# A change to a kernel

A Trainium2 kernel in raw Bass. Each change is traced through the code before it is run; then its result is given, and at the end why.

## The inputs

From the reference program:

~~~python
kernel_name = 'mk_hybrid_d1_jaxref_r8_e5d653'
~~~

The reference program's inputs, by name, type and shape:

~~~text
L0_attn_a_x: float32 [4, 1024, 128]
L0_attn_a_qkv_w: float32 [384, 128]
L0_attn_a_qkv_b: float32 [384]
L0_attn_a_out_w: float32 [128, 128]
L0_attn_a_out_b: float32 [128]
L0_attn_b_Wq_down: float32 [128, 1024]
L0_attn_b_Wk_down: float32 [128, 1024]
L0_attn_b_Wv_down: float32 [128, 1024]
L0_attn_b_Wq_up_c: float32 [64, 4]
L0_attn_b_Wq_up_e: float32 [64, 4]
L0_attn_b_Wk_up_c: float32 [64, 4]
L0_attn_b_Wk_up_e: float32 [64, 4]
L0_attn_b_Wv_up: float32 [64, 8]
L0_attn_b_Wc: float32 [128, 128]
L0_ffn_W_exp: float32 [128, 512]
L0_ffn_b_exp: float32 [512]
L0_ffn_up_weights: float32 [9, 256, 2, 2]
L0_ffn_up_bias: float32 [512]
L0_ffn_down_weights: float32 [9, 256, 2, 2]
L0_ffn_W_con: float32 [512, 128]
L0_ffn_b_con: float32 [128]
L0_ffn_down_bias: float32 [128]
~~~

## The kernel

This version passes the check below. Parts that the changes do not touch are left out, as marked.

~~~python
from contextlib import ExitStack
import numpy as np
import concourse.bass as bass
from concourse import mybir
P = 128
B = 4
T = 1024
D = 128
H = 16
DH = D // H
HG = 4
G = H // HG
KT = T // P
CH = 512
CT = CH // P
NC = T // CH
HID = 512
HC = HID // P
STAGES = 9
LAT = 64
VW = DH + 1
SPLIT = 3
R_SPLIT = SPLIT * SPLIT * DH
R_BIAS = 3 * KT
R_MAX = R_SPLIT + R_BIAS
R_ALL = R_MAX + SPLIT
LEAD = 16
ROWS_LAG = 6
SIDES = 3
EPS = 1e-5
SCALE = float(np.float32(1.0) / np.sqrt(np.float32(DH)))
BIG = 1e30
F32 = mybir.dt.float32
BF16 = mybir.dt.bfloat16
ALU = mybir.AluOpType
ACT = mybir.ActivationFunctionType
AX_X = mybir.AxisListType.X
# ... lines 38 to 52 left out
def build(nc, x, out, wqkv, bqk, bv, wout_a, bout, ident, identb, alibi_q, alibi_k, dist, mask,
# ... lines 54 to 56 left out
    with ctx:
        def sb(name, shape, dt=F32):
            return ctx.enter_context(nc.sbuf_tensor(name, shape, dt))
        def sem(name):
            return ctx.enter_context(nc.semaphore(name))
        def sems(name, n):
            return [sem(f"{name}{i}") for i in range(n)]
        def dram(name, shape, dt):
            return nc.dram_tensor(name, shape, dt, kind="Internal").ap()
        X = sb("X", [P, B * KT, D])
        O = sb("O", [P, B * KT, D])
        V = sb("V", [P, B, KT, H * VW])
        QA = sb("QA", [R_ALL, G, HG, T], BF16)
        KA = sb("KA", [R_ALL, G, HG, T], BF16)
        VR = sb("VR", [P, G, KT, HG * VW])
        DIST = sb("DIST", [P, H, P], BF16)
        MASK = sb("MASK", [P, 2, P], BF16)
        IDB = sb("IDB", [P, P], BF16)
        ID = sb("ID", [P, P])
        MX = sb("MX", [P, 2, HG * KT, NC])
        NM = sb("NM", [P, 3, HG * KT])
        MP = sb("MP", [P, 2, SPLIT, HG * KT], BF16)
        MT = sb("MT", [SPLIT * HG * KT, G, P], BF16)
        OT = sb("OT", [P, NC, CH])
        RD = sb("RD", [P, 2, CT * HG])
        WQKV = sb("WQKV", [P, 3, D])
        BQK = sb("BQK", [P, 2])
        BV = sb("BV", [P, D])
        WOUT = sb("WOUT", [P, 2, D])
        BOUT = sb("BOUT", [P, D])
        WB = sb("WB", [P, 5, D])
        UP = sb("UP", [P, 5, DH])
        SIGN = sb("SIGN", [P, DH])
        BD = sb("BD", [P, 5, 2, DH])
        COS = sb("COS", [P, T])
        SIN = sb("SIN", [P, T])
        WUP = sb("WUP", [P, HID])
        BUP = sb("BUP", [P, HC])
        UPB = sb("UPB", [P, HC])
        WDNT = sb("WDNT", [P, HID])
        WDN = sb("WDN", [P, HC, D])
        BEFF = sb("BEFF", [1, HID])
        FB = sb("FB", [P, 2, D])
        HALF = sb("HALF", [P, CT])
        CHAIN = 10 * CH
        WORK = sb("WORK", [P, 2 * CHAIN])
        SPL = sb("SPL", [P, 2, 2, SPLIT, CH], BF16)
        STATS = sb("STATS", [P, 2, CT, 6])
        MV = sb("MV", [P, 2, CT, 2])
        VE = sb("VE", [P, 2, CT])
        RS = sb("RS", [P, 2, CT])
        def work(j, at, n=1):
            return WORK[:, j * CHAIN + at * CH:j * CHAIN + (at + n) * CH]
        xn = [work(j, 0) for j in range(2)]
        xt = [work(j, 1) for j in range(2)]
        os_ = [work(j, 2) for j in range(2)]
        ott = [work(j, 3) for j in range(2)]
        gel = [work(j, 4, HC) for j in range(2)]
        q32 = [work(j, 8) for j in range(2)]
        rot = [work(j, 9) for j in range(2)]
        rest = xn
        PR = WORK[:, 0:4 * 2 * CH].rearrange("p (s h q) -> p s h q", s=4, h=2)
        DOWN = O[:, 0:3 * 8, :].rearrange("p (k j) c -> p k j c", k=3)
        at = 8 * CH
        WST = WORK[:, at:at + 4 * CH].rearrange("p (b w) -> p b w", b=2)
        TMP = WORK[:, at + 4 * CH:at + 6 * CH].rearrange("p (b w) -> p b w", b=4)
        YW = WORK[:, at + 6 * CH:at + 8 * CH].rearrange("p (b w) -> p b w", b=2)
        YB = WORK[:, at + 8 * CH:at + 10 * CH].rearrange("p (b w) -> p b w", b=2)
        YC = WORK[:, at + 10 * CH:at + 12 * CH].rearrange("p (b w) -> p b w", b=2)
        PS = ctx.enter_context(nc.psum_tensor("PS", [P, 8, CH], F32))
        SM_BANK, OT_BANK = 4, 7
        qs = [dram(f"qs{i}", [B, SPLIT, DH, H, T], BF16) for i in range(2)]
        ks = [dram(f"ks{i}", [B, SPLIT, DH, H, T], BF16) for i in range(2)]
# ... lines 130 to 139 left out
        out_sem = sem("out_sem")
        block = ctx.enter_context(nc.Block())
        ENGINES = 5
        X_LOADS = B + 4
# ... lines 144 to 149 left out
        class Chunks:
            def __init__(self, name, layer, attended, ffn, project):
                self.layer, self.attended, self.ffn, self.project = layer, attended, ffn, project
                self.norms = 1 + (1 if attended and project is not None else 0)
                self.turns = self.norms + (1 if attended else 0)
                self.wides = (HC if ffn else 0) + (0 if project is None else (2 if project == 0 else 4))
                self.rows = (1 if attended else 0) + (1 if ffn else 0) + (0 if project is None else 1)
                self.split = 4 if project == 0 else 5
                self.o_copied = sems(f"{name}_o_copied", 2)
                self.x_biased = sems(f"{name}_x_biased", 2)
                self.x_added = sems(f"{name}_x_added", 2)
                self.stats_done = sems(f"{name}_stats_done", 2)
                self.mv_done = sems(f"{name}_mv_done", 2)
                self.var_ready = sems(f"{name}_var_ready", 2)
                self.rstd_ready = sems(f"{name}_rstd_ready", 2)
                self.xn_ready = sems(f"{name}_xn_ready", 2)
                self.turn_full = sems(f"{name}_turn_full", 2)
                self.turn_free = sems(f"{name}_turn_free", 2)
                self.row_full = sems(f"{name}_row_full", 2)
                self.row_free = sems(f"{name}_row_free", 2)
                self.wide_full = sems(f"{name}_wide_full", 2)
                self.wide_free = sems(f"{name}_wide_free", 2)
                self.split_step = sems(f"{name}_split_step", 2)
                self.stored = sems(f"{name}_stored", 2)
        CA = Chunks("pa", 0, False, False, 0)
        CB = Chunks("pb", 0, True, True, 1)
        CC = Chunks("pc", 1, True, True, None)
        def bank(j, i):
            return PS[:, 4 * j + i, :]
        def tile0(it, j):
            return it * KT + j * CT
        def chunks_pe(pe, c):
# ... lines 182 to 186 left out
            def normed(it, j, i, k):
                pe.wait_ge(c.xn_ready[j], it * c.norms + (k + 1))
                turn(it, j, i, xn[j])
            def wide(it, j, n, lhs):
                pe.wait_ge(c.wide_free[j], it * c.wides + (n + 1))
                pe.matmul(bank(j, 2 + n % 2), lhs, xt[j], start=True, stop=True).then_inc(c.wide_full[j], 1)
            def row_bank(it, j, n):
                pe.wait_ge(c.row_free[j], it * c.rows + (n + 1))
            for j in range(2):
                pe.sem_inc(c.row_full[j], 1)
            with pe.Fori(0, B) as it:
                turns = 0
                if c.attended:
                    for j in range(2):
                        pe.wait_ge(c.o_copied[j], it + 1)
                        turn(it, j, 0, os_[j])
                    for j in range(2):
                        pe.wait_ge(c.turn_free[j], it * c.turns + 2)
                        row_bank(it, j, 0)
                        for t in range(CT):
                            mm = pe.matmul(bank(j, 1)[:, t * P:(t + 1) * P], ott[j][:, t * P:(t + 1) * P],
                                           WOUT[:, c.layer, :], start=True, stop=True)
                        mm.then_inc(c.row_full[j], 1)
                    turns = 1
                for j in range(2):
                    normed(it, j, turns, 0)
                for j in range(2):
                    pe.wait_ge(c.turn_free[j], it * c.turns + (turns + 2))
                turns += 1
                if c.ffn:
                    for n in range(HC):
                        for j in range(2):
                            wide(it, j, n, WUP[:, n * P:(n + 1) * P])
                    for j in range(2):
                        row_bank(it, j, 1)
                        pe.wait_ge(c.wide_free[j], it * c.wides + (HC + 2))
                        for t in range(CT):
                            for n in range(HC):
                                mm = pe.matmul(bank(j, 1)[:, t * P:(t + 1) * P],
                                               gel[j][:, n * CH + t * P:n * CH + (t + 1) * P],
                                               WDN[:, n, :], start=(n == 0), stop=(n == HC - 1))
                        mm.then_inc(c.row_full[j], 1)
                    if c.project is not None:
                        for j in range(2):
                            normed(it, j, turns, 1)
                        for j in range(2):
                            pe.wait_ge(c.turn_free[j], it * c.turns + (turns + 2))
                if c.project is not None:
                    first = HC if c.ffn else 0
                    for j in range(2):
                        for k in range(c.wides - first):
                            wide(it, j, first + k, WQKV[:, k, :] if c.project == 0 else WB[:, k, :])
                    for j in range(2):
                        row_bank(it, j, c.rows - 1)
                        for t in range(CT):
                            mm = pe.matmul(bank(j, 1)[:, t * P:(t + 1) * P], xt[j][:, t * P:(t + 1) * P],
                                           WQKV[:, 2, :] if c.project == 0 else WB[:, 4, :],
                                           start=True, stop=True)
                        mm.then_inc(c.row_full[j], 1)
        def chunks_act(act, c):
            def turn(it, j, i, dst):
                act.wait_ge(c.turn_full[j], it * c.turns + (i + 1))
                act.wait_ge(c.row_full[j], it * c.rows + 1)
                nc.scalar.copy(dst, bank(j, 0)).then_inc(c.turn_free[j], 1)
            for j in range(2):
                act.sem_inc(c.turn_free[j], 1)
                act.sem_inc(c.wide_free[j], 2)
            with act.Fori(0, B) as it:
                turns = 0
                if c.attended:
                    for j in range(2):
                        turn(it, j, 0, ott[j])
                    turns = 1
                for j in range(2):
                    turn(it, j, turns, xt[j])
                if c.ffn:
                    for n in range(HC):
                        for j in range(2):
                            act.wait_ge(c.wide_full[j], it * c.wides + (n + 1))
                            if n == 0:
                                act.wait_ge(c.row_full[j], it * c.rows + 2)
                            nc.scalar.activation(gel[j][:, n * CH:(n + 1) * CH], bank(j, 2 + n % 2), ACT.Gelu,
                                                 bias=BUP[:, n:n + 1]).then_inc(c.wide_free[j], 1)
                    if c.project is not None:
                        for j in range(2):
                            turn(it, j, turns + 1, xt[j])
        def chunks_pool(pool, c):
            with pool.Fori(0, B) as it:
                if c.attended:
                    for j in range(2):
                        wait_apart(pool, c.turn_free[j], it * c.turns + 1)
                        nc.gpsimd.tensor_copy(os_[j].rearrange("p (t d) -> p t d", t=CT),
                                              O[:, bass.ds(tile0(it, j), CT), :]).then_inc(c.o_copied[j], 1)
                        if c.layer == 0:
                            xs = X[:, bass.ds(tile0(it, j), CT), :]
                            nc.gpsimd.tensor_tensor(xs, xs, BOUT[:, :].unsqueeze(1).broadcast_to([P, CT, D]),
                                                    ALU.add).then_inc(c.x_biased[j], 1)
                for k in range(c.norms):
                    for j in range(2):
                        pool.wait_ge(c.var_ready[j], it * c.norms + (k + 1))
                        nc.gpsimd.tensor_tensor(RS[:, j, :], VE[:, j, :], HALF[:, :],
                                                ALU.pow).then_inc(c.rstd_ready[j], 1)
        def chunks_dve(dve, c):
            def xs(it, j):
                return X[:, bass.ds(tile0(it, j), CT), :]
            def four(ap):
                return ap.rearrange("p (t d) -> p t d", t=CT)
            def add(it, j, n, k):
                dve.wait_ge(c.row_full[j], it * c.rows + (n + 2))
                if n == 0 and c.layer == 0:
                    dve.wait_ge(c.x_biased[j], it + 1)
                nc.vector.tensor_tensor(xs(it, j), four(bank(j, 1)), xs(it, j), ALU.add).then_inc(c.x_added[j], 1)
                dve.wait_ge(c.x_added[j], it * adds + (k + 1))
            def free_row(j):
                dve.sem_inc(c.row_free[j], 1)
            adds = (1 if c.attended else 0) + (2 if c.ffn else 0)
            def stats(it, j, k):
                for t in range(CT):
                    s = nc.vector.bn_stats(STATS[:, j, t, :],
                                           X[:, bass.ds(tile0(it, j) + t, 1), :].rearrange("p a d -> p (a d)"))
# ... lines 307 to 313 left out
            def norm(it, j, i, k):
                dve.wait_ge(c.rstd_ready[j], it * c.norms + (k + 1))
                dve.wait_ge(c.turn_free[j], it * c.turns + (i + 1))
                for t in range(CT):
                    s = nc.vector.tensor_scalar(xn[j][:, t * P:(t + 1) * P],
                                                X[:, bass.ds(tile0(it, j) + t, 1), :].rearrange("p a d -> p (a d)"),
                                                MV[:, j, t, 0:1], RS[:, j, t:t + 1], ALU.subtract, ALU.mult)
                s.then_inc(c.xn_ready[j], 1)
            def ffn_bias(it, j, k):
                dve.wait_ge(c.xn_ready[j], it * c.norms + 1)
                nc.vector.tensor_tensor(xs(it, j), xs(it, j),
                                        FB[:, 0, :].unsqueeze(1).broadcast_to([P, CT, D]), ALU.add)\
                    .then_inc(c.x_added[j], 1)
                dve.wait_ge(c.x_added[j], it * adds + (k + 1))
            def project(it, j, first):
                step = it * 2 * c.split
                dve.wait_ge(c.stored[j], it * 32 + 1)
                for qk in range(2):
                    scale = SCALE if qk == 0 else 1.0
                    s0 = qk * c.split
                    if c.project == 0:
                        n = first + qk
                        dve.wait_ge(c.wide_full[j], it * c.wides + (n + 1))
                        nc.vector.tensor_scalar(q32[j], bank(j, 2 + n % 2), BQK[:, qk:qk + 1], scale,
                                                ALU.add, ALU.mult).then_inc(c.wide_free[j], 1)
                        dve.wait_ge(c.wide_free[j], it * c.wides + (n + 3))
                    else:
                        cols = slice(j * CH, (j + 1) * CH)
                        for i, (dst, table) in enumerate(((rest[j], COS), (rot[j], SIN))):
                            n = first + 2 * qk + i
                            dve.wait_ge(c.wide_full[j], it * c.wides + (n + 1))
                            nc.vector.scalar_tensor_tensor(out=dst, in0=bank(j, 2 + n % 2), scalar=scale,
                                                           in1=table[:, cols], op0=ALU.mult,
                                                           op1=ALU.mult).then_inc(c.wide_free[j], 1)
                        dve.wait_ge(c.wide_free[j], it * c.wides + (n + 3))
                        nc.vector.tensor_tensor(q32[j], rest[j], rot[j], ALU.add).then_inc(c.split_step[j], 1)
                        s0 += 1
                        dve.wait_ge(c.split_step[j], step + s0)
                    for k, (dst, a, b) in enumerate(((SPL[:, j, qk, 0, :], q32[j], None),
                                                     (rest[j], q32[j], SPL[:, j, qk, 0, :]),
                                                     (SPL[:, j, qk, 1, :], rest[j], None),
                                                     (SPL[:, j, qk, 2, :], rest[j], SPL[:, j, qk, 1, :]))):
                        if b is None:
                            s = nc.vector.tensor_copy(dst, a)
                        else:
                            s = nc.vector.tensor_tensor(dst, a, b, ALU.subtract)
                        s.then_inc(c.split_step[j], 1)
                        s0 += 1
                        dve.wait_ge(c.split_step[j], step + s0)
            def values(it, j):
                n = c.rows - 1
                dve.wait_ge(c.row_full[j], it * c.rows + (n + 2))
                for t in range(CT):
                    dst = V[:, bass.ds(it, 1), j * CT + t, :].rearrange("p a (h w) -> p (a h) w", h=H)[:, :, 0:DH]
                    src = bank(j, 1)[:, t * P:(t + 1) * P].rearrange("p (h d) -> p h d", h=H)
                    if c.project == 0:
                        s = nc.vector.tensor_tensor(dst, src, BV[:, :].rearrange("p (h d) -> p h d", h=H), ALU.add)
                    else:
                        s = nc.vector.tensor_copy(dst, src)
                s.then_inc(c.row_free[j], 1)
            for j in range(2):
                dve.sem_inc(c.row_free[j], 1)
            with dve.Fori(0, B) as it:
                turns, k = 0, 0
                if c.attended:
                    for j in range(2):
                        add(it, j, 0, 0)
                        free_row(j)
                        stats(it, j, 0)
                    turns, k = 1, 1
                else:
                    for j in range(2):
                        stats(it, j, 0)
                for j in range(2):
                    norm(it, j, turns, 0)
                if c.ffn:
                    for j in range(2):
                        ffn_bias(it, j, 1)
                        add(it, j, 1, 2)
                        free_row(j)
                        if c.project is not None:
                            stats(it, j, 1)
                    if c.project is not None:
                        for j in range(2):
                            norm(it, j, turns + 1, 1)
                if c.project is not None:
                    for j in range(2):
                        project(it, j, HC if c.ffn else 0)
                    for j in range(2):
                        values(it, j)
        def chunks_sp(sp, c):
            if c.project is not None:
                for j in range(2):
                    sp.sem_inc(c.stored[j], 1)
            with sp.Fori(0, B) as it:
                for j in range(2):
                    if c.project is None:
                        sp.wait_ge(c.x_added[j], it * 3 + 3)
                        sp.dma_start(out[bass.ds(it, 1), j * CH:(j + 1) * CH, :]
                                     .rearrange("a (t p) d -> p (a t) d", p=P),
                                     X[:, bass.ds(tile0(it, j), CT), :]).then_inc(out_sem, 16)
                        continue
                    for qk, scratch in enumerate((qs[c.project], ks[c.project])):
                        sp.wait_ge(c.split_step[j], it * 2 * c.split + (qk + 1) * c.split)
                        sp.dma_start(scratch[bass.ds(it, 1), :, :, :, j * CH:(j + 1) * CH]
                                     .rearrange("a s d h t -> (d h) (a s) t"),
                                     SPL[:, j, qk, :, :]).then_inc(c.stored[j], 16)
# ... lines 421 to 423 left out
            if c.project is None:
                sp.wait_ge(out_sem, 16 * 2 * B)
# ... lines 426 to 497 left out
        AA, AB = Attention(0), Attention(1)
# ... lines 499 to 613 left out
        def attention_dve(dve, a):
            RCHAIN = 5
# ... lines 616 to 848 left out
        def _(pe):
# ... lines 850 to 852 left out
            pe.wait_ge(CA.row_free[0], B * CA.rows + 1)
# ... lines 854 to 902 left out
def kernel(**inputs):
# ... lines 904 to 939 left out
    args = {k[3:]: nc.dram_tensor(k, v.shape, mybir.dt.from_np(v.dtype), kind="ExternalInput").ap()
            for k, v in arrays.items()}
    out = nc.dram_tensor("out", (B, T, D), F32, kind="ExternalOutput").ap()
# ... lines 943 to 946 left out
~~~

## The check

Each version is built for the chip and then run in the instruction-level simulator with its race detector on. The run must end, and the outputs must be finite and agree with the reference within bounds. A version can fail by a data race, a semaphore race, a deadlock, NaN or inf, wrong values, a read of memory that it has not written, or a refusal by the build. The simulator fills memory that was never written with NaN and refuses most reads of bytes that still belong to an earlier tile. The race detector takes semaphore waits and drains, with what follows from them, as order. Queue order serves between TensorE's matmuls and transposes, except in the row-tile case below; on another engine it does not order a compute instruction's write after an earlier compute instruction's read, whatever the distance. It also counts as data races, when nothing orders them, two engines on one PSUM bank and 32-partition quadrant, reads included; two matmuls from different row tiles of one tiling mode into one bank and quadrant; and two Pool instructions in which different Q7 cores both read or both write the same 16 partitions, the cores being counted from each operand's start partition. A wait on an engine's compute instruction covers its earlier compute instructions. Most reads of SBUF or PSUM bytes last written under another tensor's name are refused, padding included.

## Change 1, to the kernel above

~~~diff
--- before.py
+++ after.py
@@ -100,6 +100,7 @@
         HALF = sb("HALF", [P, CT])
         CHAIN = 10 * CH
         WORK = sb("WORK", [P, 2 * CHAIN])
+        ROT = WDNT
         SPL = sb("SPL", [P, 2, 2, SPLIT, CH], BF16)
         STATS = sb("STATS", [P, 2, CT, 6])
         MV = sb("MV", [P, 2, CT, 2])
@@ -113,8 +114,7 @@
         ott = [work(j, 3) for j in range(2)]
         gel = [work(j, 4, HC) for j in range(2)]
         q32 = [work(j, 8) for j in range(2)]
-        rot = [work(j, 9) for j in range(2)]
-        rest = xn
+        rest = [work(j, 9) for j in range(2)]
         PR = WORK[:, 0:4 * 2 * CH].rearrange("p (s h q) -> p s h q", s=4, h=2)
         DOWN = O[:, 0:3 * 8, :].rearrange("p (k j) c -> p k j c", k=3)
         at = 8 * CH
@@ -150,160 +150,212 @@
         class Chunks:
             def __init__(self, name, layer, attended, ffn, project):
                 self.layer, self.attended, self.ffn, self.project = layer, attended, ffn, project
-                self.norms = 1 + (1 if attended and project is not None else 0)
-                self.turns = self.norms + (1 if attended else 0)
-                self.wides = (HC if ffn else 0) + (0 if project is None else (2 if project == 0 else 4))
-                self.rows = (1 if attended else 0) + (1 if ffn else 0) + (0 if project is None else 1)
+                self.norms = 2 if ffn and project is not None else 1
+                self.turns = self.norms + attended
+                self.first_wide = HC if ffn else 0
+                self.projections = (0 if project is None else (2 if project == 0 else 4))
+                self.wides = self.first_wide + self.projections
                 self.split = 4 if project == 0 else 5
-                self.o_copied = sems(f"{name}_o_copied", 2)
-                self.x_biased = sems(f"{name}_x_biased", 2)
-                self.x_added = sems(f"{name}_x_added", 2)
-                self.stats_done = sems(f"{name}_stats_done", 2)
-                self.mv_done = sems(f"{name}_mv_done", 2)
-                self.var_ready = sems(f"{name}_var_ready", 2)
-                self.rstd_ready = sems(f"{name}_rstd_ready", 2)
-                self.xn_ready = sems(f"{name}_xn_ready", 2)
-                self.turn_full = sems(f"{name}_turn_full", 2)
-                self.turn_free = sems(f"{name}_turn_free", 2)
-                self.row_full = sems(f"{name}_row_full", 2)
-                self.row_free = sems(f"{name}_row_free", 2)
-                self.wide_full = sems(f"{name}_wide_full", 2)
-                self.wide_free = sems(f"{name}_wide_free", 2)
-                self.split_step = sems(f"{name}_split_step", 2)
-                self.stored = sems(f"{name}_stored", 2)
-        CA = Chunks("pa", 0, False, False, 0)
-        CB = Chunks("pb", 0, True, True, 1)
-        CC = Chunks("pc", 1, True, True, None)
+                self.lag = 2 if ffn else 1
+                def two(signal, used=True):
+                    return sems(f"{name}_{signal}", 2) if used else None
+                self.o_copied = two("o_copied", attended)
+                self.x_biased = two("x_biased", attended and layer == 0)
+                self.ffn_biased = two("ffn_biased", ffn)
+                self.x_added = two("x_added", attended)
+                self.stats_done = two("stats_done")
+                self.mv_done = two("mv_done")
+                self.var_ready = two("var_ready")
+                self.rstd_ready = two("rstd_ready")
+                self.xn_ready = two("xn_ready")
+                self.turn_full = two("turn_full")
+                self.turn_free = two("turn_free")
+                self.y_full = two("y_full", attended)
+                self.y_used = two("y_used", attended)
+                self.d_full = two("d_full", ffn)
+                self.d_used = two("d_used", ffn)
+                self.v_full = two("v_full", project is not None)
+                self.v_used = two("v_used", project is not None)
+                self.wide_full = two("wide_full")
+                self.gelu_done = two("gelu_done", ffn)
+                self.proj_used = two("proj_used", project is not None)
+                self.split_step = two("split_step", project is not None)
+                self.stored = two("stored", project is not None)
+        CA = Chunks("pa", 0, 0, 0, 0)
+        CB = Chunks("pb", 0, 1, 1, 1)
+        CC = Chunks("pc", 1, 1, 1, None)
+        def slots(e, c, slot):
+            def at(it, k, lag):
+                if isinstance(it, int):
+                    n = NC * it + k - lag
+                    return divmod(n, NC) if 0 <= n < NC * B else None
+                back, j = divmod(k - lag, NC)
+                return (it + back if back else it), j
+            def batch(it):
+                for k in range(NC):
+                    where = (at(it, k, 0), at(it, k, 1) if c.ffn else None,
+                             at(it, k, c.lag) if c.project is not None else None)
+                    if any(w is not None for w in where):
+                        slot(*where)
+            batch(0)
+            with e.Fori(1, B) as it:
+                batch(it)
+            batch(B)
         def bank(j, i):
             return PS[:, 4 * j + i, :]
         def tile0(it, j):
             return it * KT + j * CT
+        def blocks(it, j, n=CT, first=0):
+            at = tile0(it, j) + first
+            return slice(at, at + n) if isinstance(it, int) else bass.ds(at, n)
+        def block_of(it):
+            return slice(it, it + 1) if isinstance(it, int) else bass.ds(it, 1)
         def chunks_pe(pe, c):
             def turn(it, j, i, src):
                 pe.wait_ge(c.turn_free[j], it * c.turns + (i + 1))
                 for t in range(CT):
                     mm = pe.transpose(bank(j, 0)[:, t * P:(t + 1) * P], src[:, t * P:(t + 1) * P], ID[:, :])
                 mm.then_inc(c.turn_full[j], 1)
-            def normed(it, j, i, k):
+            def normed(it, j, k):
                 pe.wait_ge(c.xn_ready[j], it * c.norms + (k + 1))
-                turn(it, j, i, xn[j])
+                turn(it, j, c.attended + k, xn[j])
             def wide(it, j, n, lhs):
-                pe.wait_ge(c.wide_free[j], it * c.wides + (n + 1))
+                m, own = (n - 2, 1) if n >= 2 else (n - 2 + c.wides, 0)
+                if m < c.first_wide:
+                    pe.wait_ge(c.gelu_done[j], it * HC + (own * HC + m + 1))
+                else:
+                    pe.wait_ge(c.proj_used[j], it * c.projections
+                               + (own * c.projections + m - c.first_wide + 1))
                 pe.matmul(bank(j, 2 + n % 2), lhs, xt[j], start=True, stop=True).then_inc(c.wide_full[j], 1)
-            def row_bank(it, j, n):
-                pe.wait_ge(c.row_free[j], it * c.rows + (n + 1))
+            def rows(it, j, src, weights, full):
+                for t in range(CT):
+                    mm = pe.matmul(bank(j, 1)[:, t * P:(t + 1) * P], src[j][:, t * P:(t + 1) * P], weights,
+                                   start=True, stop=True)
+                mm.then_inc(full[j], 1)
+            def slot(first, second, third):
+                if first and c.attended:
+                    it, j = first
+                    pe.wait_ge(c.o_copied[j], it + 1)
+                    turn(it, j, 0, os_[j])
+                if second:
+                    it, j = second
+                    pe.wait_ge(c.turn_free[j], it * c.turns + (c.attended + 2))
+                    for n in range(HC):
+                        wide(it, j, n, WUP[:, n * P:(n + 1) * P])
+                if first and c.attended:
+                    it, j = first
+                    pe.wait_ge(c.turn_free[j], it * c.turns + 2)
+                    pe.wait_ge(c.d_used[j], it + 1)
+                    rows(it, j, ott, WOUT[:, c.layer, :], c.y_full)
+                if second:
+                    it, j = second
+                    if c.v_used is not None:
+                        pe.wait_ge(c.v_used[j], it + 1)
+                    pe.wait_ge(c.y_used[j], it + 2)
+                    pe.wait_ge(c.gelu_done[j], it * HC + 2 * HC)
+                    for t in range(CT):
+                        for n in range(HC):
+                            mm = pe.matmul(bank(j, 1)[:, t * P:(t + 1) * P],
+                                           gel[j][:, n * CH + t * P:n * CH + (t + 1) * P],
+                                           WDN[:, n, :], start=(n == 0), stop=(n == HC - 1))
+                    mm.then_inc(c.d_full[j], 1)
+                if third:
+                    it, j = third
+                    pe.wait_ge(c.turn_free[j], it * c.turns + (c.turns + 1))
+                    for k in range(c.wides - c.first_wide):
+                        wide(it, j, c.first_wide + k, WQKV[:, k, :] if c.project == 0 else WB[:, k, :])
+                    pe.wait_ge(c.v_used[j], it + 1)
+                    if c.ffn:
+                        pe.wait_ge(c.d_used[j], it + 2)
+                        if isinstance(it, int) and it == B - 1:
+                            pe.wait_ge(c.y_used[j], it + 2)
+                        else:
+                            pe.wait_ge(c.y_used[j], it + 3)
+                    rows(it, j, xt, WQKV[:, 2, :] if c.project == 0 else WB[:, 4, :], c.v_full)
+                if first:
+                    normed(*first, 0)
+                if second and c.norms == 2:
+                    normed(*second, 1)
             for j in range(2):
-                pe.sem_inc(c.row_full[j], 1)
-            with pe.Fori(0, B) as it:
-                turns = 0
-                if c.attended:
-                    for j in range(2):
-                        pe.wait_ge(c.o_copied[j], it + 1)
-                        turn(it, j, 0, os_[j])
-                    for j in range(2):
-                        pe.wait_ge(c.turn_free[j], it * c.turns + 2)
-                        row_bank(it, j, 0)
-                        for t in range(CT):
-                            mm = pe.matmul(bank(j, 1)[:, t * P:(t + 1) * P], ott[j][:, t * P:(t + 1) * P],
-                                           WOUT[:, c.layer, :], start=True, stop=True)
-                        mm.then_inc(c.row_full[j], 1)
-                    turns = 1
-                for j in range(2):
-                    normed(it, j, turns, 0)
-                for j in range(2):
-                    pe.wait_ge(c.turn_free[j], it * c.turns + (turns + 2))
-                turns += 1
-                if c.ffn:
+                for s in (c.y_full, c.d_full, c.v_full):
+                    if s is not None:
+                        pe.sem_inc(s[j], 1)
+            slots(pe, c, slot)
+        def chunks_act(act, c):
+            def turn(it, j, i, dst, readers):
+                act.wait_ge(c.turn_full[j], it * c.turns + (i + 1))
+                if readers is not None:
+                    act.wait_ge(readers[j], it + 1)
+                nc.scalar.copy(dst, bank(j, 0)).then_inc(c.turn_free[j], 1)
+            def slot(first, second, third):
+                if first and c.attended:
+                    turn(*first, 0, ott[first[1]], c.y_full)
+                if second:
+                    it, j = second
                     for n in range(HC):
-                        for j in range(2):
-                            wide(it, j, n, WUP[:, n * P:(n + 1) * P])
-                    for j in range(2):
-                        row_bank(it, j, 1)
-                        pe.wait_ge(c.wide_free[j], it * c.wides + (HC + 2))
-                        for t in range(CT):
-                            for n in range(HC):
-                                mm = pe.matmul(bank(j, 1)[:, t * P:(t + 1) * P],
-                                               gel[j][:, n * CH + t * P:n * CH + (t + 1) * P],
-                                               WDN[:, n, :], start=(n == 0), stop=(n == HC - 1))
-                        mm.then_inc(c.row_full[j], 1)
-                    if c.project is not None:
-                        for j in range(2):
-                            normed(it, j, turns, 1)
-                        for j in range(2):
-                            pe.wait_ge(c.turn_free[j], it * c.turns + (turns + 2))
-                if c.project is not None:
-                    first = HC if c.ffn else 0
-                    for j in range(2):
-                        for k in range(c.wides - first):
-                            wide(it, j, first + k, WQKV[:, k, :] if c.project == 0 else WB[:, k, :])
-                    for j in range(2):
-                        row_bank(it, j, c.rows - 1)
-                        for t in range(CT):
-                            mm = pe.matmul(bank(j, 1)[:, t * P:(t + 1) * P], xt[j][:, t * P:(t + 1) * P],
-                                           WQKV[:, 2, :] if c.project == 0 else WB[:, 4, :],
-                                           start=True, stop=True)
-                        mm.then_inc(c.row_full[j], 1)
-        def chunks_act(act, c):
-            def turn(it, j, i, dst):
-                act.wait_ge(c.turn_full[j], it * c.turns + (i + 1))
-                act.wait_ge(c.row_full[j], it * c.rows + 1)
-                nc.scalar.copy(dst, bank(j, 0)).then_inc(c.turn_free[j], 1)
+                        act.wait_ge(c.wide_full[j], it * c.wides + (n + 1))
+                        if n == 0:
+                            act.wait_ge(c.d_full[j], it + 1)
+                        nc.scalar.activation(gel[j][:, n * CH:(n + 1) * CH], bank(j, 2 + n % 2), ACT.Gelu,
+                                             bias=BUP[:, n:n + 1]).then_inc(c.gelu_done[j], 1)
+                if third and c.project == 1:
+                    it, j = third
+                    act.wait_ge(c.v_full[j], it + 2)
+                    nc.scalar.copy(values_of(it, j), bank(j, 1).rearrange("p (t h d) -> p t h d", t=CT, h=H))\
+                        .then_inc(c.v_used[j], 1)
+                if first:
+                    turn(*first, c.attended, xt[first[1]], None if c.project is None else c.v_full)
+                if second and c.norms == 2:
+                    turn(*second, c.attended + 1, xt[second[1]], None)
             for j in range(2):
                 act.sem_inc(c.turn_free[j], 1)
-                act.sem_inc(c.wide_free[j], 2)
-            with act.Fori(0, B) as it:
-                turns = 0
-                if c.attended:
-                    for j in range(2):
-                        turn(it, j, 0, ott[j])
-                    turns = 1
-                for j in range(2):
-                    turn(it, j, turns, xt[j])
                 if c.ffn:
-                    for n in range(HC):
-                        for j in range(2):
-                            act.wait_ge(c.wide_full[j], it * c.wides + (n + 1))
-                            if n == 0:
-                                act.wait_ge(c.row_full[j], it * c.rows + 2)
-                            nc.scalar.activation(gel[j][:, n * CH:(n + 1) * CH], bank(j, 2 + n % 2), ACT.Gelu,
-                                                 bias=BUP[:, n:n + 1]).then_inc(c.wide_free[j], 1)
-                    if c.project is not None:
-                        for j in range(2):
-                            turn(it, j, turns + 1, xt[j])
+                    act.sem_inc(c.gelu_done[j], HC)
+            slots(act, c, slot)
+        def values_of(it, j):
+            return V[:, block_of(it), j * CT:(j + 1) * CT, :]\
+                .rearrange("p a t (h w) -> p (a t) h w", h=H)[:, :, :, 0:DH]
         def chunks_pool(pool, c):
-            with pool.Fori(0, B) as it:
-                if c.attended:
-                    for j in range(2):
-                        wait_apart(pool, c.turn_free[j], it * c.turns + 1)
-                        nc.gpsimd.tensor_copy(os_[j].rearrange("p (t d) -> p t d", t=CT),
-                                              O[:, bass.ds(tile0(it, j), CT), :]).then_inc(c.o_copied[j], 1)
-                        if c.layer == 0:
-                            xs = X[:, bass.ds(tile0(it, j), CT), :]
-                            nc.gpsimd.tensor_tensor(xs, xs, BOUT[:, :].unsqueeze(1).broadcast_to([P, CT, D]),
-                                                    ALU.add).then_inc(c.x_biased[j], 1)
-                for k in range(c.norms):
-                    for j in range(2):
-                        pool.wait_ge(c.var_ready[j], it * c.norms + (k + 1))
-                        nc.gpsimd.tensor_tensor(RS[:, j, :], VE[:, j, :], HALF[:, :],
-                                                ALU.pow).then_inc(c.rstd_ready[j], 1)
+            def power(it, j, k):
+                pool.wait_ge(c.var_ready[j], it * c.norms + (k + 1))
+                nc.gpsimd.tensor_tensor(RS[:, j, :], VE[:, j, :], HALF[:, :], ALU.pow).then_inc(c.rstd_ready[j], 1)
+            def bias(it, j, row, sem_):
+                xs = X[:, blocks(it, j), :]
+                nc.gpsimd.tensor_tensor(xs, xs, row.unsqueeze(1).broadcast_to([P, CT, D]),
+                                        ALU.add).then_inc(sem_[j], 1)
+            def slot(first, second, third):
+                if first and c.attended:
+                    it, j = first
+                    wait_apart(pool, c.turn_free[j], it * c.turns + 1)
+                    nc.gpsimd.tensor_copy(os_[j].rearrange("p (t d) -> p t d", t=CT),
+                                          O[:, blocks(it, j), :]).then_inc(c.o_copied[j], 1)
+                    if c.layer == 0:
+                        bias(it, j, BOUT[:, :], c.x_biased)
+                if first:
+                    power(*first, 0)
+                if first and c.ffn:
+                    it, j = first
+                    wait_apart(pool, c.xn_ready[j], it * c.norms + 1)
+                    bias(it, j, FB[:, 0, :], c.ffn_biased)
+                if second and c.norms == 2:
+                    power(*second, 1)
+            slots(pool, c, slot)
         def chunks_dve(dve, c):
-            def xs(it, j):
-                return X[:, bass.ds(tile0(it, j), CT), :]
-            def four(ap):
-                return ap.rearrange("p (t d) -> p t d", t=CT)
-            def add(it, j, n, k):
-                dve.wait_ge(c.row_full[j], it * c.rows + (n + 2))
-                if n == 0 and c.layer == 0:
-                    dve.wait_ge(c.x_biased[j], it + 1)
-                nc.vector.tensor_tensor(xs(it, j), four(bank(j, 1)), xs(it, j), ALU.add).then_inc(c.x_added[j], 1)
+            adds = c.attended + c.ffn
+            def add(it, j, k, full, used, biased):
+                dve.wait_ge(full[j], it + 2)
+                if biased is not None:
+                    dve.wait_ge(biased[j], it + 1)
+                xs = X[:, blocks(it, j), :]
+                nc.vector.tensor_tensor(xs, bank(j, 1).rearrange("p (t d) -> p t d", t=CT), xs,
+                                        ALU.add).then_inc(c.x_added[j], 1)
                 dve.wait_ge(c.x_added[j], it * adds + (k + 1))
-            def free_row(j):
-                dve.sem_inc(c.row_free[j], 1)
-            adds = (1 if c.attended else 0) + (2 if c.ffn else 0)
+                dve.sem_inc(used[j], 1)
+            def row_of(it, j, t):
+                return X[:, blocks(it, j, 1, t), :].rearrange("p a d -> p (a d)")
             def stats(it, j, k):
                 for t in range(CT):
-                    s = nc.vector.bn_stats(STATS[:, j, t, :],
-                                           X[:, bass.ds(tile0(it, j) + t, 1), :].rearrange("p a d -> p (a d)"))
+                    s = nc.vector.bn_stats(STATS[:, j, t, :], row_of(it, j, t))
                 s.then_inc(c.stats_done[j], 1)
                 wait_apart(dve, c.stats_done[j], it * c.norms + (k + 1))
                 for t in range(CT):
@@ -311,118 +363,102 @@
                 s.then_inc(c.mv_done[j], 1)
                 dve.wait_ge(c.mv_done[j], it * c.norms + (k + 1))
                 nc.vector.tensor_scalar(VE[:, j, :], MV[:, j, :, 1], EPS, None, ALU.add).then_inc(c.var_ready[j], 1)
-            def norm(it, j, i, k):
+            def norm(it, j, k):
                 dve.wait_ge(c.rstd_ready[j], it * c.norms + (k + 1))
-                dve.wait_ge(c.turn_free[j], it * c.turns + (i + 1))
+                dve.wait_ge(c.turn_free[j], it * c.turns + (c.attended + k + 1))
                 for t in range(CT):
-                    s = nc.vector.tensor_scalar(xn[j][:, t * P:(t + 1) * P],
-                                                X[:, bass.ds(tile0(it, j) + t, 1), :].rearrange("p a d -> p (a d)"),
+                    s = nc.vector.tensor_scalar(xn[j][:, t * P:(t + 1) * P], row_of(it, j, t),
                                                 MV[:, j, t, 0:1], RS[:, j, t:t + 1], ALU.subtract, ALU.mult)
                 s.then_inc(c.xn_ready[j], 1)
-            def ffn_bias(it, j, k):
-                dve.wait_ge(c.xn_ready[j], it * c.norms + 1)
-                nc.vector.tensor_tensor(xs(it, j), xs(it, j),
-                                        FB[:, 0, :].unsqueeze(1).broadcast_to([P, CT, D]), ALU.add)\
-                    .then_inc(c.x_added[j], 1)
-                dve.wait_ge(c.x_added[j], it * adds + (k + 1))
-            def project(it, j, first):
+            def project(it, j, qk):
+                if qk == 0:
+                    dve.wait_ge(c.stored[j], it * 32 + 1)
+                scale = SCALE if qk == 0 else 1.0
                 step = it * 2 * c.split
-                dve.wait_ge(c.stored[j], it * 32 + 1)
-                for qk in range(2):
-                    scale = SCALE if qk == 0 else 1.0
-                    s0 = qk * c.split
+                s0 = qk * c.split
+                if c.project == 0:
+                    n = c.first_wide + qk
+                    dve.wait_ge(c.wide_full[j], it * c.wides + (n + 1))
+                    nc.vector.tensor_scalar(q32[j], bank(j, 2 + n % 2), BQK[:, qk:qk + 1], scale,
+                                            ALU.add, ALU.mult).then_inc(c.proj_used[j], 1)
+                    dve.wait_ge(c.proj_used[j], it * c.projections + (c.projections + qk + 1))
+                else:
+                    cols = slice(j * CH, (j + 1) * CH)
+                    for i, (dst, table) in enumerate(((rest[j], COS), (ROT[:, :], SIN))):
+                        n = c.first_wide + 2 * qk + i
+                        dve.wait_ge(c.wide_full[j], it * c.wides + (n + 1))
+                        nc.vector.scalar_tensor_tensor(out=dst, in0=bank(j, 2 + n % 2), scalar=scale,
+                                                       in1=table[:, cols], op0=ALU.mult,
+                                                       op1=ALU.mult).then_inc(c.proj_used[j], 1)
+                    dve.wait_ge(c.proj_used[j], it * c.projections + (c.projections + 2 * qk + 2))
+                    nc.vector.tensor_tensor(q32[j], rest[j], ROT[:, :], ALU.add).then_inc(c.split_step[j], 1)
+                    s0 += 1
+                    dve.wait_ge(c.split_step[j], step + s0)
+                for dst, a, b in ((SPL[:, j, qk, 0, :], q32[j], None),
+                                  (rest[j], q32[j], SPL[:, j, qk, 0, :]),
+                                  (SPL[:, j, qk, 1, :], rest[j], None),
+                                  (SPL[:, j, qk, 2, :], rest[j], SPL[:, j, qk, 1, :])):
+                    if b is None:
+                        s = nc.vector.tensor_copy(dst, a)
+                    else:
+                        s = nc.vector.tensor_tensor(dst, a, b, ALU.subtract)
+                    s.then_inc(c.split_step[j], 1)
+                    s0 += 1
+                    dve.wait_ge(c.split_step[j], step + s0)
+            def values(it, j):
+                dve.wait_ge(c.v_full[j], it + 2)
+                nc.vector.tensor_tensor(values_of(it, j), bank(j, 1).rearrange("p (t h d) -> p t h d", t=CT, h=H),
+                                        BV[:, :].rearrange("p (h d) -> p h d", h=H).unsqueeze(1)
+                                        .broadcast_to([P, CT, H, DH]), ALU.add).then_inc(c.v_used[j], 1)
+            def slot(first, second, third):
+                if first:
+                    if c.attended:
+                        add(*first, 0, c.y_full, c.y_used, c.x_biased if c.layer == 0 else None)
+                    stats(*first, 0)
+                    norm(*first, 0)
+                if second:
+                    add(*second, 1, c.d_full, c.d_used, c.ffn_biased)
+                    if c.norms == 2:
+                        stats(*second, 1)
+                if third:
+                    project(*third, 0)
+                if second and c.norms == 2:
+                    norm(*second, 1)
+                if third:
+                    project(*third, 1)
                     if c.project == 0:
-                        n = first + qk
-                        dve.wait_ge(c.wide_full[j], it * c.wides + (n + 1))
-                        nc.vector.tensor_scalar(q32[j], bank(j, 2 + n % 2), BQK[:, qk:qk + 1], scale,
-                                                ALU.add, ALU.mult).then_inc(c.wide_free[j], 1)
-                        dve.wait_ge(c.wide_free[j], it * c.wides + (n + 3))
-                    else:
-                        cols = slice(j * CH, (j + 1) * CH)
-                        for i, (dst, table) in enumerate(((rest[j], COS), (rot[j], SIN))):
-                            n = first + 2 * qk + i
-                            dve.wait_ge(c.wide_full[j], it * c.wides + (n + 1))
-                            nc.vector.scalar_tensor_tensor(out=dst, in0=bank(j, 2 + n % 2), scalar=scale,
-                                                           in1=table[:, cols], op0=ALU.mult,
-                                                           op1=ALU.mult).then_inc(c.wide_free[j], 1)
-                        dve.wait_ge(c.wide_free[j], it * c.wides + (n + 3))
-                        nc.vector.tensor_tensor(q32[j], rest[j], rot[j], ALU.add).then_inc(c.split_step[j], 1)
-                        s0 += 1
-                        dve.wait_ge(c.split_step[j], step + s0)
-                    for k, (dst, a, b) in enumerate(((SPL[:, j, qk, 0, :], q32[j], None),
-                                                     (rest[j], q32[j], SPL[:, j, qk, 0, :]),
-                                                     (SPL[:, j, qk, 1, :], rest[j], None),
-                                                     (SPL[:, j, qk, 2, :], rest[j], SPL[:, j, qk, 1, :]))):
-                        if b is None:
-                            s = nc.vector.tensor_copy(dst, a)
-                        else:
-                            s = nc.vector.tensor_tensor(dst, a, b, ALU.subtract)
-                        s.then_inc(c.split_step[j], 1)
-                        s0 += 1
-                        dve.wait_ge(c.split_step[j], step + s0)
-            def values(it, j):
-                n = c.rows - 1
-                dve.wait_ge(c.row_full[j], it * c.rows + (n + 2))
-                for t in range(CT):
-                    dst = V[:, bass.ds(it, 1), j * CT + t, :].rearrange("p a (h w) -> p (a h) w", h=H)[:, :, 0:DH]
-                    src = bank(j, 1)[:, t * P:(t + 1) * P].rearrange("p (h d) -> p h d", h=H)
-                    if c.project == 0:
-                        s = nc.vector.tensor_tensor(dst, src, BV[:, :].rearrange("p (h d) -> p h d", h=H), ALU.add)
-                    else:
-                        s = nc.vector.tensor_copy(dst, src)
-                s.then_inc(c.row_free[j], 1)
+                        values(*third)
             for j in range(2):
-                dve.sem_inc(c.row_free[j], 1)
-            with dve.Fori(0, B) as it:
-                turns, k = 0, 0
-                if c.attended:
-                    for j in range(2):
-                        add(it, j, 0, 0)
-                        free_row(j)
-                        stats(it, j, 0)
-                    turns, k = 1, 1
-                else:
-                    for j in range(2):
-                        stats(it, j, 0)
-                for j in range(2):
-                    norm(it, j, turns, 0)
-                if c.ffn:
-                    for j in range(2):
-                        ffn_bias(it, j, 1)
-                        add(it, j, 1, 2)
-                        free_row(j)
-                        if c.project is not None:
-                            stats(it, j, 1)
-                    if c.project is not None:
-                        for j in range(2):
-                            norm(it, j, turns + 1, 1)
+                for s in (c.y_used, c.d_used, c.v_used):
+                    if s is not None:
+                        dve.sem_inc(s[j], 1)
                 if c.project is not None:
-                    for j in range(2):
-                        project(it, j, HC if c.ffn else 0)
-                    for j in range(2):
-                        values(it, j)
+                    dve.sem_inc(c.proj_used[j], c.projections)
+            slots(dve, c, slot)
         def chunks_sp(sp, c):
+            def slot(first, second, third):
+                if c.project is None and second:
+                    it, j = second
+                    sp.wait_ge(c.x_added[j], it * 2 + 2)
+                    sp.dma_start(out[block_of(it), j * CH:(j + 1) * CH, :]
+                                 .rearrange("a (t p) d -> p (a t) d", p=P),
+                                 X[:, blocks(it, j), :]).then_inc(out_sem, 16)
+                if third:
+                    it, j = third
+                    for qk, scratch in enumerate((qs[c.project], ks[c.project])):
+                        sp.wait_ge(c.split_step[j], it * 2 * c.split + (qk + 1) * c.split)
+                        sp.dma_start(scratch[block_of(it), :, :, :, j * CH:(j + 1) * CH]
+                                     .rearrange("a s d h t -> (d h) (a s) t"),
+                                     SPL[:, j, qk, :, :]).then_inc(c.stored[j], 16)
             if c.project is not None:
                 for j in range(2):
                     sp.sem_inc(c.stored[j], 1)
-            with sp.Fori(0, B) as it:
-                for j in range(2):
-                    if c.project is None:
-                        sp.wait_ge(c.x_added[j], it * 3 + 3)
-                        sp.dma_start(out[bass.ds(it, 1), j * CH:(j + 1) * CH, :]
-                                     .rearrange("a (t p) d -> p (a t) d", p=P),
-                                     X[:, bass.ds(tile0(it, j), CT), :]).then_inc(out_sem, 16)
-                        continue
-                    for qk, scratch in enumerate((qs[c.project], ks[c.project])):
-                        sp.wait_ge(c.split_step[j], it * 2 * c.split + (qk + 1) * c.split)
-                        sp.dma_start(scratch[bass.ds(it, 1), :, :, :, j * CH:(j + 1) * CH]
-                                     .rearrange("a s d h t -> (d h) (a s) t"),
-                                     SPL[:, j, qk, :, :]).then_inc(c.stored[j], 16)
+            slots(sp, c, slot)
             for j in range(2):
                 if c.project is not None:
                     sp.wait_ge(c.stored[j], 32 * B + 1)
             if c.project is None:
-                sp.wait_ge(out_sem, 16 * 2 * B)
+                sp.wait_ge(out_sem, 16 * NC * B)
         class Attention:
             def __init__(self, layer):
                 self.layer = layer
@@ -850,7 +886,7 @@
             pe.wait_ge(x_in, 16 * X_LOADS)
             chunks_pe(pe, CA)
             pe.wait_ge(CA.turn_free[0], B * CA.turns + 1)
-            pe.wait_ge(CA.row_free[0], B * CA.rows + 1)
+            pe.wait_ge(CA.v_used[0], B + 1)
             pe.wait_ge(fold, 4)
             for kind in range(5):
                 for j in range(D // (2 * DH)):
~~~

### Trace

1. Hunks in order.
 - `ROT = WDNT`: an alias of a [P, 512] SBUF tensor.
 - `rot` removed; `rest` moves from `xn` (WORK block 0) to WORK block 9 of each chain.
 - `Chunks`: the row semaphores split into y/d/v pairs, `wide_free` into `gelu_done`/`proj_used`; `ffn_biased` is new.
 - `slots`: software pipeline with batch(0), `Fori(1, B)`, batch(B).
 - PE, ACT, Pool, DVE and SP bodies rewritten per slot; FFN bias moves from DVE to Pool, layer 1's V copy from DVE to ACT.
 - Body: `CA.row_free[0]` becomes `CA.v_used[0]`.

2. Slot arithmetic. `n = NC * it + k - lag`, B=4. In batch(0), k=0 gives lag 1 n=-1 (None) and k=1 gives n=0; lag 2 gives none. At loop it=2, lag 1 gives k=0 -> (it-1, 1) and k=1 -> (it, 0); lag 2 gives (it-1, k). batch(4): lag 0 gives 8, 9 (None), lag 1 gives 7 at k=0, lag 2 gives 6 and 7. All eight chunks appear once per stage, and a chunk's stages fall in slots s, s+1, s+2.

3. Bank (j,0). CB has turns=3, and ACT starts `turn_free` at 1. Turn 0 needs it*3+1, turn 1 it*3+2, turn 2 it*3+3. PE issues turns 0 and 1 of (it,j) in slot s, turn 2 at the end of s+1, turn 0 of it+1 at the start of s+2: counts 1,2,3,4. At it=3 they are 10, 11, 12. CC has turns=2, CA 1, and these follow the same rule.

4. Does turn 1 of it+1 overwrite `xt[j]` before the projections of it read it? Both are in s+2. ACT's `turn(*first, c.attended, xt[first[1]], ... c.v_full)` waits `v_full >= it+1`; with PE's initial 1, that needs the preceding trip's V matmuls, which follow its wides on TensorE. Turn 2 passes no reader, but ACT has already waited `wide_full` for all four Gelu inputs. In CC, the previous trip's four Gelu waits likewise precede the overwrite.

5. Banks (j,2), (j,3). CB: wides=8, `proj_used` starts at 4, `gelu_done` at 4. n=0: m=6, own=0, wait `proj_used >= it*4+3`; for it=1 that is 7 = 4+3, the previous third projection. n=4: m=2, wait `gelu_done >= it*4+7`. n=6: m=4, wait `proj_used >= it*4+5`, the current first projection. CA: n=0 waits it*2+1 against an initial 2. CC: n=0 has m=2, waiting it*4+3 on Gelu. Each names the exact reader of the bank.

6. Bank (j,1) now has the order y(it), d(it), y(it+1), v(it), d(it+1). Can y meet an unread v? y(it+1) waits `d_used >= it+2`; d(it) earlier waited `v_used >= it+1`, meaning v(it-1) was read. d waits `y_used >= it+2`. v waits `d_used >= it+2` and `y_used >= it+3`, that is y(it+1). In the loop, third's trip is loop-1, at most 2, asking 5 = 1+4. In batch(4), it=3 is an int and asks 5 too. No wait exceeds the total, and PE/DVE/ACT never share the bank unordered.

7. `v_used` in CB has two incrementers: DVE's initial `sem_inc` and ACT's copies. Can ACT satisfy the first wait? ACT's copy needs `v_full >= 2`, after PE's rows, after PE's `v_used >= 1`. Thus only DVE can meet 1, and later values follow both. The separate initial engine creates no ambiguity.

8. Deadlock in a steady CB slot. PE: turn 0, up-wides, y, d, projections, v, then norms' turns. ACT: turn 0, Gelus, V copy, turns. DVE: y add, stats, norm, d add, stats, `project(*third, 0)`, norm, `project(*third, 1)`. PE's projection n=6 needs DVE's qk=0, which needs n=4, 5 already issued and earlier adds whose matmuls PE has issued. DVE's y add precedes v's wait for it. Pool: copy, BOUT, power, FB after `xn_ready` of first, power of second. DVE reaches first's norm before it needs second's work, whose FB was issued in the preceding slot. Every wait points to an earlier step of the slot or a previous slot.

9. X sharing. Pool's `bias(it, j, FB[:, 0, :], c.ffn_biased)` waits `xn_ready`, covering DVE's stats and norm reads; DVE's d add waits `ffn_biased >= it+1`. `x_biased` similarly guards y. `x_added` counts it*2+1, it*2+2; SP's output waits the second.

10. Statistics. RS is rewritten after `var_ready`, whose DVE instruction follows the preceding norm for that j. The bn_aggr lines are partly left out; the printed `stats_done` wait precedes them and covers earlier MV reads. VE's earlier Pool read is covered by `rstd_ready`. norm k=1 waits `turn_free >= it*3+3`, so turn 1 has read xn. Pool's `os_` write waits it*3+1, after the last turn 0.

11. ROT, one buffer for both j. DVE writes rest and ROT, waits `proj_used` at it*4+6 for qk=0 (4 initial plus 2), adds, waits `split_step`; the next ROT write is later. Could norm(second) intervene? It touches xn and RS only. Width 512 = CH. WDNT's prior readers are in left-out lines, and CB comes after the fold; the same WUP/WDN serve CB and CC, so no printed line needs WDNT again. The tensor name is unchanged.

12. SPL. qk=0 waits `stored >= it*32+1`, both previous DMAs at 16 each; the Trainium skill says only the full count proves landing, and 32 is both full counts.

13. V operands. V's h step is 9 and t step is 144 = 16*9, so destination dims merge to a step-9 run. ACT reads PSUM and writes SBUF, which is legal; Pool's new operands are SBUF only. ACT's V writes against attention's readers rest on `end_phase`, left out; DVE's final V writes already had no printed chunk wait, so they depended on it too.

14. After CA, PE waits `v_used[0] >= 5`: the last j=0 V read. DVE's project for (3,1) may still run, whereas formerly it preceded the j=0 release. Does the fold touch banks 4 to 7? Its output lines are left out; the waits name chain 0's turn and row banks. No printed line shows a clash.

15. Resources. Chunk semaphores: 26+44+32=102 against 96; the other counts are left out, growth is six. SBUF does not grow. `wait_apart` now also receives integer targets; its body is left out.

16. No fault follows from printed lines. Riskiest access: v(it) into bank (j,1) after y(it+1), closed by `pe.wait_ge(c.y_used[j], it + 3)` with the it == B - 1 exception. Remaining exposure is the fold's banks after CA and the hidden phase ends. The forecast is a pass.

Verdict before the run: it passes the check (chance of passing: 73 in 100).

### Result

The version passed the check.

## Why change 1 passed

A near version failed with a semaphore race:

~~~text
SemaphoreRace: Activation (I-2728) increments semaphore 174:pb_wide_free0 from 10 to 11 and is not ordered after DVE (I-6382)'s wait for it >= 10, which can be met by DVE (I-6378) (incremented it to 10) and also by this update: on hardware the wait may pass after either.
~~~

From that version to this one (the hunks that bear on the fault; 5 others are left out):

~~~diff
--- before.py
+++ after.py
@@ -177,5 +178,6 @@
                 self.v_used = two("v_used", project is not None)
                 self.wide_full = two("wide_full")
-                self.wide_free = two("wide_free")
+                self.gelu_done = two("gelu_done", ffn)
+                self.proj_used = two("proj_used", project is not None)
                 self.split_step = two("split_step", project is not None)
                 self.stored = two("stored", project is not None)
@@ -219,5 +221,10 @@
                 turn(it, j, c.attended + k, xn[j])
             def wide(it, j, n, lhs):
-                pe.wait_ge(c.wide_free[j], it * c.wides + (n + 1))
+                m, own = (n - 2, 1) if n >= 2 else (n - 2 + c.wides, 0)
+                if m < c.first_wide:
+                    pe.wait_ge(c.gelu_done[j], it * HC + (own * HC + m + 1))
+                else:
+                    pe.wait_ge(c.proj_used[j], it * c.projections
+                               + (own * c.projections + m - c.first_wide + 1))
                 pe.matmul(bank(j, 2 + n % 2), lhs, xt[j], start=True, stop=True).then_inc(c.wide_full[j], 1)
             def rows(it, j, src, weights, full):
@@ -291,5 +298,5 @@
                             act.wait_ge(c.d_full[j], it + 1)
                         nc.scalar.activation(gel[j][:, n * CH:(n + 1) * CH], bank(j, 2 + n % 2), ACT.Gelu,
-                                             bias=BUP[:, n:n + 1]).then_inc(c.wide_free[j], 1)
+                                             bias=BUP[:, n:n + 1]).then_inc(c.gelu_done[j], 1)
                 if third and c.project == 1:
                     it, j = third
@@ -382,6 +390,6 @@
                         nc.vector.scalar_tensor_tensor(out=dst, in0=bank(j, 2 + n % 2), scalar=scale,
                                                        in1=table[:, cols], op0=ALU.mult,
-                                                       op1=ALU.mult).then_inc(c.wide_free[j], 1)
-                    dve.wait_ge(c.wide_free[j], it * c.wides + (n + 3))
+                                                       op1=ALU.mult).then_inc(c.proj_used[j], 1)
+                    dve.wait_ge(c.proj_used[j], it * c.projections + (c.projections + 2 * qk + 2))
                     nc.vector.tensor_tensor(q32[j], rest[j], ROT[:, :], ALU.add).then_inc(c.split_step[j], 1)
                     s0 += 1
~~~

The likeliest break was in CB, where ACT's Gelus and DVE's projections share banks (j,2) and (j,3). In the near version both incremented `wide_free`. At trip 0, j=0, DVE's last wait for the second half is `it * c.wides + (n + 3)` with n=7, so 10: 2 initial plus 8 uses. The message has DVE reach 10 and wait for it, while Activation's 10 to 11 is not ordered after that wait; that is likely the first Gelu of trip 1.

The kernel before the change shared the semaphore too. There all DVE projections came before the next trip's `norm`, so the wait led through `xn_ready` and PE to the next Gelu. The pipelined DVE slot runs `norm(*first, 0)` before `project(*third, 0)`, and PE's n=0 wide of trip 1 asked only for 9, so nothing made that Gelu follow the wait, or the increment to 10 that the wait counted.

The rule is that an increment which could also meet a wait has to be ordered after that wait, or after the increments that the wait counted. Here ACT alone increments `gelu_done` and DVE alone `proj_used`. DVE waits on its own count `it * c.projections + (c.projections + 2 * qk + 2)`, and PE's `wide` picks the semaphore of the bank's last reader.

On a chip. No chip run of this version is shown, and a pass in the simulator leaves that open.

The trace in hindsight. Step 5 decided the banks: its values 7, it*4+7 and it*4+5 recount, and each names the right reader. It did not ask who else could increment those semaphores; step 7 asked that only of `v_used`, and there its order holds. Step 11 is false in "It touches xn and RS only": `norm` also reads `row_of(it, j, t)` and `MV`; ROT stays untouched, so its conclusion stands. Steps 10 and 11, 13, 14 and 15 leaned on left-out lines: the aggregation, WDNT's earlier readers, the phase ends, the fold's banks, and the total of semaphores with `wait_apart`. The pass settles these for the simulator and the build.

To carry over. When software pipelining lets one engine's next-trip work overlap another's current trip, recheck each semaphore that both increment: the order between a wait and the other engine's next increment may have come only from the old loop order.
